# A change to a kernel

A Trainium2 kernel in raw Bass. Each change is traced through the code before it is run; then its result is given, and at the end why.

## The inputs

From the reference program:

~~~python
kernel_name = 'mk_conv_attn_hybrid_d4_conv_nchw256_r4_8990c9'
~~~

The reference program's inputs, by name, type and shape:

~~~text
x: float32 [32, 64, 16, 16]
L0_conv_dw0_w: float32 [64, 1, 3, 3]
L0_conv_dw0_s: float32 [64]
L0_conv_dw0_b: float32 [64]
L0_conv_f0_w1: float32 [128, 64, 1, 1]
L0_conv_f0_s1: float32 [128]
L0_conv_f0_b1: float32 [128]
L0_conv_f0_w2: float32 [64, 128, 1, 1]
L0_conv_f0_s2: float32 [64]
L0_conv_f0_b2: float32 [64]
L0_conv_wq: float32 [64, 64]
L0_conv_wkv: float32 [128, 64]
L0_conv_pos: float32 [1, 49, 64]
L0_conv_scale_p: float32 [1, 1, 64]
L0_conv_dwc_w: float32 [16, 1, 5, 5]
L0_conv_dwc_b: float32 [16]
L0_conv_proj_w: float32 [64, 64]
L0_conv_proj_b: float32 [64]
L0_conv_dw1_w: float32 [64, 1, 3, 3]
L0_conv_dw1_s: float32 [64]
L0_conv_dw1_b: float32 [64]
L0_conv_f1_w1: float32 [128, 64, 1, 1]
L0_conv_f1_s1: float32 [128]
L0_conv_f1_b1: float32 [128]
L0_conv_f1_w2: float32 [64, 128, 1, 1]
L0_conv_f1_s2: float32 [64]
L0_conv_f1_b2: float32 [64]
L1_conv_fc1_w: float32 [16, 64]
L1_conv_ln_g: float32 [16]
L1_conv_ln_b: float32 [16]
L1_conv_fc2_w: float32 [64, 16]
L1_conv_x_weight: float32 [1]
L2_attn_W_x: float32 [128, 64]
L2_attn_b_x: float32 [128]
L2_attn_W_slice: float32 [16, 16]
L2_attn_b_slice: float32 [16]
L2_attn_W_temp: float32 [1, 16]
L2_attn_b_temp: float32 [1]
L2_attn_W_out: float32 [64, 128]
L2_attn_b_out: float32 [64]
L2_ffn_U_i: float32 [64, 64]
L2_ffn_V_i: float32 [64, 64]
L2_ffn_b_i: float32 [64]
L2_ffn_U_f: float32 [64, 64]
L2_ffn_V_f: float32 [64, 64]
L2_ffn_b_f: float32 [64]
L2_ffn_U_c: float32 [64, 64]
L2_ffn_V_c: float32 [64, 64]
L2_ffn_b_c: float32 [64]
L2_ffn_U_o: float32 [64, 64]
L2_ffn_V_o: float32 [64, 64]
L2_ffn_b_o: float32 [64]
L3_attn_q_weight: float32 [64, 64]
L3_ffn_gate_w: float32 [64, 16]
L3_ffn_gate_b: float32 [16]
L3_ffn_w1: float32 [16, 64, 128]
L3_ffn_w2: float32 [16, 64, 128]
L3_ffn_w3: float32 [16, 128, 64]
~~~

## The kernel

This version passes the check below. Parts that the changes do not touch are left out, as marked.

~~~python
from contextlib import ExitStack
import numpy as np
import concourse.bass as bass
from concourse import mybir
ALU = mybir.AluOpType
ACT = mybir.ActivationFunctionType
AXX = mybir.AxisListType.X
F32 = mybir.dt.float32
F16 = mybir.dt.float16
BF16 = mybir.dt.bfloat16
P = 128
C = 64
B = 32
HB = B // 2
SIDE = 16
HW = SIDE * SIDE
COLS = HB * HW
TW = 512
TILES = COLS // TW
# ... lines 20 to 24 left out
HD = 16
# ... lines 26 to 58 left out
def tile_of(ap, t):
    return ap[:, bass.ds(t * TW, TW)]
# ... lines 61 to 76 left out
        def sb(name, shape, dt=F32):
            return c.enter_context(nc.sbuf_tensor(f"L{layer}_{name}", shape, dt))
        sem = c.enter_context(StageSemaphores(nc, f"L{layer}"))
        taps = sb("taps", [P, 9])
        diag = sb("diag", [P, len(PE_TAPS), P])
# ... lines 82 to 91 left out
        down_done, branch_ready, out_ready, stat_ready = (sem("down_done"), sem("branch_ready"),
                                                          sem("out_ready"), sem("stat_ready"))
        if layer == 0:
            scale_ready, weights_ready = sem("scale_ready"), sem("weights_ready")
# ... lines 96 to 276 left out
                dve.tensor_scalar(diag[:, n, :], p["ident"], taps[:, q:q + 1], None, ALU.mult)\
# ... lines 278 to 303 left out
def attention_stage(nc, m, x2):
# ... lines 305 to 313 left out
    with ExitStack() as c:
        def sb(name, shape, dt=F32):
            return c.enter_context(nc.sbuf_tensor(f"att_{name}", shape, dt))
        sem = c.enter_context(StageSemaphores(nc, "att"))
        sc, wq, wk, floor, pos, pad, xw, val = (m.att[n] for n in "sc wq wk floor pos pad xw val".split())
        bias, pad_norm = sb("bias", [P, 1]), sb("pad_norm", [P, 5, 2])
# ... lines 320 to 336 left out
        bank = m.bank
# ... lines 338 to 384 left out
        def _(pe):
# ... lines 386 to 435 left out
            def kv_mixed(G, j):
# ... lines 437 to 444 left out
                for a in range(2):
                    r = slice(SLOT * a, SLOT * (a + 1))
                    for h in range(2):
                        out = mixed_kv(j)[C * h:C * (h + 1), a * TW:a * TW + MW]
                        pe.matmul(out, kn[r, G % 2, j * P + C * h:j * P + C * (h + 1)],
                                  valm[r, j, h].rearrange("p w n -> p (w n)"), start=True, stop=False,
                                  skip_group_check=True)
                        mm = pe.matmul(out.rearrange("p (w n) -> p w n", w=W)[:, :, C:HC],
                                       pad[r, 4, C * h:C * (h + 1)],
                                       p["padind"][r, :].rearrange("p (w n) -> p w n", w=W), start=False, stop=True,
                                       skip_group_check=True)
# ... lines 456 to 536 left out
        def _(act):
# ... lines 538 to 571 left out
            def root(G):
                act.wait_ge(s["s2_ready"], G + 1)
                act.wait_ge(s["s6_ready"], G + 1)
                if G:
                    act.wait_ge(s["kn_ready"], G)
                act.activation(roots[:], norms[:], ACT.Sqrt).then_inc(s["root_ready"], 1)
# ... lines 578 to 589 left out
            def finish_run(r):
# ... lines 591 to 600 left out
                for j in range(n):
                    act.wait_ge(s["proj_done"], done + j + 1)
                    act.activation(proj[:, GU * j * P:GU * (j + 1) * P], bank[YT_BANK[j]][:], ACT.Identity,
                                   bias=bias[:, 0:1]).then_inc(s["proj_ready"], 1)
# ... lines 605 to 631 left out
        def _(dve):
            count = [0]
            def link(ins):
                count[0] += 1
                ins.then_inc(s["setup"], 1)
                dve.wait_ge(s["setup"], count[0])
# ... lines 638 to 677 left out
            def normalise(G):
# ... lines 679 to 683 left out
                dve.tensor_tensor(fk[:], roots[:, 0, 0:8], inverse[:, 0:8], ALU.mult).then_inc(s["inv_ready"], 1)
                dve.wait_ge(s["inv_ready"], 2 * G + 2)
                if G >= 2:
                    dve.wait_ge(s["kv_done"], kv_count(G - 1))
                dve.tensor_tensor(grouped(kn[:, G % 2]), grouped(cube[:, G % 2, 0]),
                                  fk[:].unsqueeze(2).broadcast_to([P, 8, C]), ALU.mult).then_inc(s["kn_ready"], 1)
# ... lines 690 to 708 left out
            def divide(G):
                dve.wait_ge(s["y_done"], kv_count(G + 1))
                ps = wide[3][:].rearrange("p (h n) -> p h n", h=2)[:, :, 0:GU * HC].rearrange(
# ... lines 712 to 716 left out
                dve.reciprocal(den[:, 1], den[:, 0]).then_inc(s["den_ready"], 1)
# ... lines 718 to 727 left out
            def add_conv(r):
# ... lines 729 to 731 left out
                for k in range(n):
                    dve.wait_ge(s["conv_done"], rounds_before(r) + k + 1)
                    y = ysum[:, 0:nu, :].rearrange("p u (h c) -> p (u h) c", h=2).rearrange(
                        "p g (d n) -> p d g n", d=HD)[:, per * k:per * (k + 1)]
# ... lines 736 to 753 left out
            mask_mixed(FULL, 0)
            cube_of(FULL + 1)
            mask_mixed(FULL, 1)
            sum2(FULL + 1)
            mask_mixed(FULL, 2)
            sum6(FULL + 1)
            mask_mixed(FULL, 3)
            normalise(FULL + 1)
            divide(FULL)
            for j in range(GU):
# ... lines 764 to 771 stand in the diff
        sem = c.enter_context(StageSemaphores(nc, "wh"))
# ... lines 773 to 889 stand in the diff
            def link(ins):
# ... lines 891 to 998 stand in the diff
    GROUPS = TILES // GT
    with ExitStack() as c:
        def sb(name, shape):
            return c.enter_context(nc.sbuf_tensor(f"{prefix}_{name}", shape, F32))
        sem = c.enter_context(StageSemaphores(nc, prefix))
        sq, dev = sb("sq", [P, GT, TW]), sb("dev", [P, 2, GT, TW])
        std, inv = sb("std", [P, GROUPS, P]), sb("inv", [P, GROUPS, P])
        s = {n: sem(n) for n in ("warm", "centred", "sq_ready", "copied", "var_done", "std_ready", "inv_ready",
                                 "spread_done", "xn_ready")}
        block = c.enter_context(nc.Block())
        bank = m.bank
        CENTRE = (0, 1)
        VAR = (2, 3)
        SPREAD = ((4, 5, 6, 7), (0, 1, 2, 3))
        @block.tensor
        def _(pe):
            def centre(t):
                if t >= 2:
                    pe.wait_ge(s["copied"], t - 1)
                pe.matmul(bank[CENTRE[t % 2]][:], p["center"], tile_of(m.xa, t), start=True, stop=True)\
                  .then_inc(s["centred"], 1)
            def variance(t):
                i, k = t // GT, t % GT
                pe.wait_ge(s["sq_ready"], t + 1)
                for q in range(4):
                    mm = pe.matmul(bank[VAR[i]][32 * q:32 * (q + 1), 0:P],
                                   p["var_rows"][:, 32 * k:32 * (k + 1)], sq[:, k, q * P:(q + 1) * P],
                                   start=(k == 0), stop=(k == GT - 1), skip_group_check=True)
                mm.then_inc(s["var_done"], 1)
            def spread(i):
                pe.wait_ge(s["inv_ready"], i + 1)
                if i:
                    pe.wait_ge(s["copied"], TILES)
                    pe.wait_ge(s["std_ready"], GROUPS)
                for k in range(GT):
                    for q in range(4):
                        r = slice(32 * q, 32 * (q + 1))
                        mm = pe.matmul(bank[SPREAD[i][q]][:, k * P:(k + 1) * P], p["spread"][r, k * P:(k + 1) * P],
                                       inv[r, i, :], start=True, stop=True)
                mm.then_inc(s["spread_done"], 1)
# ... lines 1039 to 1049 left out
        def _(act):
            act.activation(std[:, 0, 0:1], p["ident"][:, 0:1], ACT.Sqrt).then_inc(s["warm"], 1)
            act.wait_ge(s["warm"], 1)
            def root(i):
                act.wait_ge(s["var_done"], GT * (i + 1))
                act.activation(std[:, i, :], bank[VAR[i]][:, 0:P], ACT.Sqrt, bias=m.eps5[:, 0:1])\
                   .then_inc(s["std_ready"], 1)
            for t in range(TILES):
                act.wait_ge(s["copied"], t + 1)
                if t >= GT:
                    act.wait_ge(s["var_done"], t - GT + 1)
                act.activation(sq[:, t % GT, :], dev[:, t // GT, t % GT, :], ACT.Square).then_inc(s["sq_ready"], 1)
# ... lines 1062 to 1065 left out
        def _(dve):
            def copy(t):
                dve.wait_ge(s["centred"], t + 1)
                dve.tensor_copy(dev[:, t // GT, t % GT, :], bank[CENTRE[t % 2]][:]).then_inc(s["copied"], 1)
            def invert(i):
                dve.wait_ge(s["std_ready"], i + 1)
                dve.reciprocal(inv[:, i, :], std[:, i, :]).then_inc(s["inv_ready"], 1)
            def scale(i, chunks):
                dve.wait_ge(s["spread_done"], i + 1)
                dve.wait_ge(s["copied"], GT * (i + 1))
                for q in chunks:
                    dve.tensor_tensor(out_view(i, q), bank[SPREAD[i][q]].rearrange("p (k n) -> p k n", k=GT),
                                      dev[:, i, :, q * P:(q + 1) * P], ALU.mult).then_inc(s["xn_ready"], 1)
# ... lines 1079 to 1087 left out
def slice_attention_stage(nc, m):
    p = m.par
    LOG_NEG_LOG_EPS = float(np.log(-np.log(np.float32(1e-6)), dtype=np.float32))
    with ExitStack() as c:
        def sb(name, shape, dt=F32):
            return c.enter_context(nc.sbuf_tensor(f"sl_{name}", shape, dt))
# ... lines 1094 to 1096 left out
        inv, logit = sb("inv", [P, 2, TW]), sb("logit", [P, 2, TW])
# ... lines 1098 to 1110 left out
        bank = m.bank
        R = 2 * HEADS
        XP, XT, TM, LG, ET, GT, OB = bank[0], bank[1], bank[2], bank[3:5], bank[5], bank[6], bank[7]
        def run(engine, step, between=None):
# ... lines 1115 to 1127 left out
        def _(pe):
            def step(t, k, ahead, first, second, third):
# ... lines 1130 to 1141 left out
                def temperatures():
                    pe.wait_ge(s["xps_ready"], 2 * u + 3)
                    pe.wait_ge(s["iv_ready"], 2 * u + 1)
                    for h in range(2):
                        for q in range(4):
                            mm = pe.matmul(TM[32 * q:32 * (q + 1), 0:P], p["temp_rows"][:, 32 * h:32 * (h + 1)],
                                           xps[:, h, q * P:(q + 1) * P], start=(h == 0), stop=(h == 1),
                                           skip_group_check=True)
# ... lines 1150 to 1154 left out
                def spread(h):
                    pe.wait_ge(s["inv_temp"], u + 1)
                    if h:
                        pe.wait_ge(s["iv_ready"], 2 * u + 2)
                    for q in range(4):
                        mm = pe.matmul(TM[:, q * P:(q + 1) * P], p["temp_spread"][:, (4 * h + q) * P:(4 * h + q + 1) * P],
                                       temp[:], start=True, stop=True)
                    mm.then_inc(s["spread_done"], 1)
# ... lines 1163 to 1249 left out
        def _(dve):
# ... lines 1251 to 1257 left out
            def step(t, k, ahead, first, second, third):
                u = t + 1
                def tokens(h):
                    dve.wait_ge(s["gt_done"], u + 1)
                    dve.wait_ge(s["xpt_done"], 2 * u + h + 1)
                    dve.tensor_copy(xpt[:, 1 - k, :, h * P:(h + 1) * P], XT[:].rearrange("p (q n) -> p q n", q=4))\
                       .then_inc(s["xpt_ready"], 1)
# ... lines 1265 to 1310 left out
                if third:
                    dve.wait_ge(s["o_done"], t + 2)
                    xa = tile_of(m.xa, t - 1)
# ... lines 1314 to 1370 left out
        def _(pool):
# ... lines 1372 to 1381 left out
            for g, n in enumerate("gio"):
                half = 1.0 if n == "g" else 0.5
# ... lines 1384 to 1396 left out
def lstm_stage(nc, m, normed):
# ... lines 1398 to 1402 left out
    with ExitStack() as c:
        def sb(name, shape, dt=F32):
            return c.enter_context(nc.sbuf_tensor(f"ls_{name}", shape, dt))
        xn = m.xn_steps
# ... lines 1407 to 1410 left out
        sq, root, wide_root = sb("sq", [P, 2, 2 * P]), sb("root", [P, 3, 8]), sb("wide_root", [P, 2, 2 * P])
# ... lines 1412 to 1416 left out
        u, bias, vh, vl, h1, h2 = m.u, m.ls_bias, m.vh, m.vl, m.h1, m.h2
# ... lines 1418 to 1421 left out
        bank = m.bank
# ... lines 1423 to 1432 left out
        def spread(n):
            return bank[4 + 2 * n][:, 2 * P:4 * P]
# ... lines 1435 to 1615 left out
            act.sem_inc(s["q_ready"], 1)
# ... lines 1617 to 1735 left out
def sigmoid_attention_stage(nc, m):
    p = m.par
    with ExitStack() as c:
        def sb(name, shape, dt=F32):
            return c.enter_context(nc.sbuf_tensor(f"sg_{name}", shape, dt))
        sem = c.enter_context(StageSemaphores(nc, "sg"))
        x = m.xn.rearrange("p (t n) -> p t n", n=TW)
        qs = m.queries[:].rearrange("p (t n) -> p t n", n=TW)
        xn_bt = m.xn.rearrange("p (b t) -> p b t", b=HB)[:, :, HW - 16:HW]
        queries_bt = m.queries[:].rearrange("p (b t) -> p b t", b=HB)[:, :, HW - 16:HW]
        xt = sb("xt", [P, 2, TW])
# ... lines 1747 to 1753 left out
        bank = m.bank
        SB = (6, 7, 3, 2)
        @block.tensor
        def _(pe):
            def step(t, k, prepare, attend):
# ... lines 1759 to 1769 left out
                def values(b):
                    pe.wait_ge(s["att_ready"], 4 * t + 2 * b + 6)
                    for q in range(2):
                        for h in range(2):
                            mm = pe.matmul(bank[k][C * h:C * (h + 1), b * HW:(b + 1) * HW],
                                           xt[:, k, (2 * b + q) * P + C * h:(2 * b + q) * P + C * (h + 1)],
                                           att[:, 2 * b + h, q * HW:(q + 1) * HW], start=(q == 0), stop=(q == 1),
                                           skip_group_check=True)
# ... lines 1778 to 1819 left out
        def _(dve):
            dve.sem_inc(s["xt_ready"], 1)
            dve.sem_inc(s["out_ready"], 2)
            dve.wait_ge(s["q_done"], 1)
            dve.tensor_copy(queries_bt, bank[4][:, 0:2 * P].rearrange("p (b t) -> p b t", b=HB)).then_inc(s["q_ready"], 1)
            def step(t, k, prepare, attend):
# ... lines 1826 to 1829 left out
                    dve.tensor_copy(xt[:, 1 - k, :], bank[5][:]).then_inc(s["xt_ready"], 1)
                if attend:
                    dve.wait_ge(s["v_done"], 4 * t + 4 + 8)
                    xa = tile_of(m.xa, t)
                    dve.tensor_tensor(xa, bank[k][:], xa, ALU.add).then_inc(s["out_ready"], 1)
# ... lines 1835 to 1850 left out
            dve.tensor_scalar(wscale[:], top[:, 1:2], 2.0 ** 12, None, ALU.mult).then_inc(s["scale_ready"], 1)
# ... lines 1852 to 1854 left out
def route_stage(nc, m):
    p = m.par
    G = TILES * 4 * 2
    with ExitStack() as c:
        def sb(name, shape, dt=F32):
            return c.enter_context(nc.sbuf_tensor(f"ro_{name}", shape, dt))
# ... lines 1861 to 1871 left out
        bank = m.bank
# ... lines 1873 to 1921 left out
            def link(ins):
                count[0] += 1
                ins.then_inc(s["step"], 1)
                dve.wait_ge(s["step"], count[0])
# ... lines 1926 to 1954 left out
def expert_stage(nc, m):
    p = m.par
    GS = 4
    NG = TILES * E // GS
    GT = E // GS
    with ExitStack() as c:
        def sb(name, shape, dt=F32):
            return c.enter_context(nc.sbuf_tensor(f"ex_{name}", shape, dt))
# ... lines 1963 to 2053 left out
        def _(act):
            act.activation(gated[:, 0, 0:1], p["ident"][:, 0:1], ACT.Silu).then_inc(s["warm"], 1)
            act.wait_ge(s["warm"], 1)
            for n in range(TILES * E):
# ... lines 2058 to 2060 left out
                act.activation(gated[:, n % 2, :], pair_of_up(n // GS, 2 * (n % GS))[:], ACT.Silu,
                               scale=m.unscale[:, 0:1]).then_inc(s["gated_ready"], 1)
# ... lines 2063 to 2069 left out
        def _(dve):
            def hidden(n):
# ... lines 2072 to 2078 left out
                if n % E == E // 2 + 1 and t < TILES:
                    dve.wait_ge(s["xh_ready"], t)
                    dve.scalar_tensor_tensor(m.xl[:, t % 2], m.xn[:, t * TW:(t + 1) * TW], XSCALE, m.xh[:, t % 2],
                                             ALU.mult, ALU.subtract).then_inc(s["xl_ready"], 1)
            def weigh(G, r):
# ... lines 2084 to 2087 left out
                if r == 0:
                    dve.wait_ge(d_landed[G % GT], 32 * (t + 1))
# ... lines 2090 to 2109 left out
def build(nc, x, dram, out):
    m = Mem()
    m.x, m.dram, m.out = x, dram, out
    with ExitStack() as c:
        m.chunk = {n: c.enter_context(nc.sbuf_tensor(f"par_{n}", [P, widths(n)], F32)) for n in LAYOUT}
        m.xpad = c.enter_context(nc.sbuf_tensor("xpad", [P, (HB + 1) * PADI + 2 * PADW + 2], F32))
        m.xa = c.enter_context(nc.sbuf_tensor("xa", [P, COLS], F32))
        m.wide = [c.enter_context(nc.psum_tensor(f"wide{k}", [P, 2 * TW], F32)) for k in range(4)]
        m.bank = [m.wide[k // 2][:, k % 2 * TW:(k % 2 + 1) * TW] for k in range(8)]
# ... lines 2119 to 2123 left out
        m.eps5 = m.par["eps5"]
        with ExitStack() as a:
            m.att = {}
            for name, shape in (("sc", [4, P]), ("inv_sc", [P]), ("wq", [P]), ("wk", [P]), ("floor", [P]),
                                ("pos", [2, P]), ("pad", [5, P]), ("xw", [16, P]), ("val", [32, 2, C + NH])):
                m.att[name] = a.enter_context(nc.sbuf_tensor(f"att_{name}", [P] + shape, F32))
            conv_ffn_stage(nc, m, 0, m.xa)
            attention_stage(nc, m, m.xa)
        m.w12 = c.enter_context(nc.sbuf_tensor("w12", [P, 2 * E * HID], F32))
        m.w3 = c.enter_context(nc.sbuf_tensor("w3", [P, E * C], F32))
        m.stats = c.enter_context(nc.sbuf_tensor("stats", [P, HB, 6], F32))
# ... lines 2135 to 2144 stand in the diff
            setup[name] = c.enter_context(nc.sbuf_tensor(name, [P] + shape, dt))
        m.vtop, m.etop, m.vall, m.rscale = (setup[n] for n in "vtop etop vall rscale".split())
        order = list(LAYOUT["rest"])
        first = sum(LAYOUT["rest"][n] for n in order[:order.index("v_i")])
        m.recurrent = m.chunk["rest"][:, first:first + 3 * P]
        m.wtop = c.enter_context(nc.sbuf_tensor("wtop", [P, HW // 16], F32))
        m.wscale = c.enter_context(nc.sbuf_tensor("wscale", [P, 1], F32))
        m.unscale = c.enter_context(nc.sbuf_tensor("unscale", [P, 1], F32))
        m.wh, m.wl = (c.enter_context(nc.sbuf_tensor(n, [P, 2 * E * HID], F16)) for n in ("wh", "wl"))
        m.xh, m.xl = (c.enter_context(nc.sbuf_tensor(n, [P, 2, TW], F16)) for n in ("xh", "xl"))
        outer = c.enter_context(ExitStack())
        m.queries = outer.enter_context(nc.sbuf_tensor("queries", [P, COLS], F32))
        with ExitStack() as r:
# ... lines 2158 to 2161 left out
            m.u, m.vs, m.vh, m.vl, m.ls_bias = (setup[n] for n in "u vs vh vl ls_bias".split())
            m.terms, m.h1, m.h2 = (setup[n] for n in "terms h1 h2".split())
# ... lines 2164 to 2167 left out
            m.xn_steps = r.enter_context(nc.sbuf_tensor("xn_steps", [P, COLS], F32))
            lstm_stage(nc, m, m.xn.rearrange("p (b t) -> p b t", b=HB))
        sigmoid_attention_stage(nc, m)
        outer.close()
        m.route = nc.dram_tensor("route", (TILES, 2, E, TW), F32, kind="Internal").ap()
        layer_norm_stage(nc, m, "ln5", normed)
        route_stage(nc, m)
        expert_stage(nc, m)
def both(w, cols=None):
# ... lines 2177 to 2198 left out
def lay_out(v):
# ... lines 2200 to 2215 left out
    q["scale"] = rows(np.tile(v["L0_conv_scale_p"].reshape(C), 2))
# ... lines 2217 to 2256 left out
    half = (i[:, None] // C == np.arange(32)[None, :] % 2)
    tile = np.arange(32)[None, :] // 2
    q["var_rows"] = np.concatenate([(half & (tile == k)) / f(C) for k in range(4)], 1).astype(f)
    q["spread"] = np.tile(np.concatenate([(half & (tile == k)).T.astype(f) for k in range(4)], 1), (4, 1))
# ... lines 2261 to 2321 left out
~~~

## The check

Each version is built for the chip and then run in the instruction-level simulator with its race detector on. The run must end, and the outputs must be finite and agree with the reference within bounds. A version can fail by a data race, a semaphore race, a deadlock, NaN or inf, wrong values, a read of memory that it has not written, or a refusal by the build. The simulator fills memory that was never written with NaN and refuses most reads of bytes that still belong to an earlier tile. The race detector takes semaphore waits and drains, with what follows from them, as order. Queue order serves between TensorE's matmuls and transposes, except in the row-tile case below; on another engine it does not order a compute instruction's write after an earlier compute instruction's read, whatever the distance. It also counts as data races, when nothing orders them, two engines on one PSUM bank and 32-partition quadrant, reads included; two matmuls from different row tiles of one tiling mode into one bank and quadrant; and two Pool instructions in which different Q7 cores both read or both write the same 16 partitions, the cores being counted from each operand's start partition. A wait on an engine's compute instruction covers its earlier compute instructions. Most reads of SBUF or PSUM bytes last written under another tensor's name are refused, padding included.

## Change 1, to the kernel above

~~~diff
--- before.py
+++ after.py
@@ -764,8 +764,11 @@
                 mask_mixed(FULL + 1, j)
             divide(FULL + 1)
             add_conv(2)
-def whiten_stage(nc, m):
+def two_halves(v):
+    return v.rearrange("p (h n) -> p h n", h=2)
+def whiten_stage(nc, m, out_view):
     p = m.par
+    GT = 4
     with ExitStack() as c:
         def sb(name, shape, dt=F32):
             return c.enter_context(nc.sbuf_tensor(f"wh_{name}", shape, dt))
@@ -773,117 +776,183 @@
         mv = sb("mv", [P, HB, 2])
         st = sb("st", [P, 2, HB])
         gst = sb("gst", [P, 2, HB])
-        gvar, a, b, bc, xv, tmp = (sb(n, [P, HB]) for n in ("gvar", "a", "b", "bc", "xv", "tmp"))
+        gvar, a, b, bc, xv, tmp, square_a = (sb(n, [P, HB]) for n in ("gvar", "a", "b", "bc", "xv", "tmp", "square_a"))
         sums = sb("sums", [P, 4])
         scal = sb("scal", [P, 8])
         h = sb("h", [HB, 8, 2 * HD])
         hs = sb("hs", [HB, 4, 2])
         hT = sb("hT", [2 * HD, HB])
         gate = sb("gate", [P, HB])
-        xc = sb("xc", [P, 2, TW])
-        xt = sb("xt", [P, 2, TW])
-        zero = sb("zero", [P, P])
-        gram = sb("gram", [P, P])
-        half = sb("half", [P, C])
-        sigma = sb("sigma", [P, P])
-        pw = sb("pw", [P, 4, P])
-        wP = sb("wP", [P, P])
-        ga, gb = sb("ga", [P, HB]), sb("gb", [P, HB])
-        rest = sb("rest", [P, 4, TW])
-        names = ("dve_step act_step st_ready pair_done var_ready std_ready sums_ready fold_done mu_ready xm_done "
-                 "xv_ready fc1_done hvar_ready hstd_ready hrelu_ready turn_done ht_ready fc2_done sig_ready "
-                 "centre_ready xc_ready xt_done xt_ready gram_done tile_gram mask_ready folded trace_in trace_done "
-                 "sig_mat prod_done pw_ready wp_ready gate_ready x_ready rest_ready app_done out_ready "
-                 "scale_ready").split()
+        xt = sb("xt", [P, 4, TW])
+        gram = sb("gram", [P, C])
+        sigma, diag = sb("sigma", [P, P]), sb("diag", [P, P])
+        ps, qs = sb("ps", [P, 2, P]), sb("qs", [P, 2, P])
+        half_p, wP = sb("half_p", [P, P]), sb("wP", [P, P])
+        ga, gb, shift = sb("ga", [P, HB]), sb("gb", [P, HB]), sb("shift", [P, 1])
+        rest = sb("rest", [P, TILES, TW])
+        sq, dev = sb("sq", [P, GT, TW]), sb("dev", [P, TILES, TW])
+        std, inv = sb("std", [P, 2, P]), sb("inv", [P, 2, P])
+        names = ("dve_step st_ready pair_done var_ready std_ready sums_ready fold_done xv_ready fc1_done mu_ready "
+                 "xm_done hvar_ready hstd_ready hrelu_ready turn_done ht_ready fc2_done sig_ready scale_ready "
+                 "xc_ready xt_done xt_ready gram_done gram_copied folded trace_in trace_done p_ready pair_product "
+                 "q_ready cube_done wp_ready shift_done shift_ready gate_ready rest_ready app_done out_ready "
+                 "centred sq_ready copied var_done root_ready inv_ready spread_done xn_ready").split()
         s = {n: sem(n) for n in names}
         block = c.enter_context(nc.Block())
         bank = m.bank
+        SPREAD = ((6, 7, 6, 7), (0, 1, 2, 3))
         @block.tensor
         def _(pe):
-            pe.sem_inc(s["tile_gram"], 2)
-            pe.sem_inc(s["xt_done"], 2)
+            def tokens(t):
+                pe.wait_ge(s["xc_ready"], 2 * t + 2)
+                if t >= 4:
+                    pe.wait_ge(s["xt_ready"], t - 3)
+                for q in range(4):
+                    mm = pe.transpose(bank[t % 4][:, q * P:(q + 1) * P], tile_of(m.xn, t)[:, q * P:(q + 1) * P],
+                                      p["ident"])
+                mm.then_inc(s["xt_done"], 1)
+            def products(t):
+                pe.wait_ge(s["xt_ready"], t + 1)
+                for q in range(4):
+                    for n in range(2):
+                        o = xt[:, t % 4, q * P + C * n:q * P + C * (n + 1)]
+                        mm = pe.matmul(bank[7][C * n:C * (n + 1), 0:C], o, o, start=(t == 0 and q == 0),
+                                       stop=(t == TILES - 1 and q == 3), skip_group_check=True)
+                mm.then_inc(s["gram_done"], 1)
             pe.wait_ge(s["st_ready"], 1)
-            pe.matmul(bank[0][:, 0:2 * HB], p["pair"], st[:], start=True, stop=True).then_inc(s["pair_done"], 1)
+            pe.matmul(bank[4][:, 0:2 * HB], p["pair"], st[:], start=True, stop=True).then_inc(s["pair_done"], 1)
             pe.wait_ge(s["sums_ready"], 1)
-            pe.matmul(bank[1][:, 0:2], p["fold"], sums[:, 0:2], start=True, stop=True).then_inc(s["fold_done"], 1)
-            pe.matmul(bank[2][0:HB, 0:2 * HD], xv[:], p["fc1"], start=True, stop=True).then_inc(s["fc1_done"], 1)
+            pe.matmul(bank[4][:, 0:1], p["fold"], sums[:, 0:1], start=True, stop=True).then_inc(s["fold_done"], 1)
+            tokens(0)
+            tokens(1)
+            pe.wait_ge(s["xv_ready"], 1)
+            pe.matmul(bank[5][:, 0:1], p["fold"], sums[:, 1:2], start=True, stop=True).then_inc(s["fold_done"], 1)
+            pe.matmul(bank[6][0:HB, 0:2 * HD], xv[:], p["fc1"], start=True, stop=True).then_inc(s["fc1_done"], 1)
+            tokens(2)
+            tokens(3)
+            products(0)
+            products(1)
             pe.wait_ge(s["mu_ready"], 1)
-            pe.matmul(bank[3][:, 0:1], p["mean"], sums[:, 3:4], start=True, stop=True).then_inc(s["xm_done"], 1)
+            pe.matmul(bank[5][:, 0:1], p["mean"], sums[:, 3:4], start=True, stop=True).then_inc(s["xm_done"], 1)
+            tokens(4)
+            tokens(5)
+            products(2)
+            products(3)
+            tokens(6)
+            tokens(7)
+            products(4)
             pe.wait_ge(s["hrelu_ready"], 1)
-            pe.transpose(bank[2][0:2 * HD, 0:HB], h[:, 7, :], p["ident"][0:HB, 0:HB]).then_inc(s["turn_done"], 1)
+            pe.transpose(bank[6][0:2 * HD, 0:HB], h[:, 7, :], p["ident"][0:HB, 0:HB]).then_inc(s["turn_done"], 1)
+            products(5)
             pe.wait_ge(s["ht_ready"], 1)
-            pe.matmul(bank[4][:, 0:HB], p["fc2"][0:2 * HD, :], hT[:], start=True, stop=True)\
+            pe.matmul(bank[6][:, 0:HB], p["fc2"][0:2 * HD, :], hT[:], start=True, stop=True)\
               .then_inc(s["fc2_done"], 1)
-            pe.matmul(bank[7][:, 0:P], zero[:], zero[:], start=True, stop=False, skip_group_check=True)
-            with pe.Fori(0, TILES // 2) as i:
-                for k in range(2):
-                    t = 2 * i + k
-                    pe.wait_ge(s["xc_ready"], 2 * t + 2)
-                    pe.wait_ge(s["xt_ready"], t + 1)
-                    for q in range(4):
-                        mm = pe.transpose(bank[5 + k][:, q * P:(q + 1) * P], xc[:, k, q * P:(q + 1) * P], p["ident"])
-                    mm.then_inc(s["xt_done"], 1)
-                for k in range(2):
-                    t = 2 * i + k
-                    pe.wait_ge(s["xt_ready"], t + 3)
-                    for q in range(4):
-                        o = xt[:, k, q * P:(q + 1) * P]
-                        mm = pe.matmul(bank[7][:, 0:P], o, o, start=False, stop=False, skip_group_check=True)
-                    mm.then_inc(s["tile_gram"], 1)
-            pe.matmul(bank[7][:, 0:P], zero[:], zero[:], start=False, stop=True, skip_group_check=True)\
-              .then_inc(s["gram_done"], 1)
-            pe.wait_ge(s["mask_ready"], 1)
-            pe.matmul(bank[0][:, 0:P], p["fold"], gram[:], start=True, stop=True).then_inc(s["folded"], 1)
+            products(6)
+            products(7)
+            pe.wait_ge(s["gram_copied"], 1)
+            pe.matmul(bank[0][:, 0:C], p["fold"], gram[:], start=True, stop=True).then_inc(s["folded"], 1)
             pe.wait_ge(s["trace_in"], 1)
             pe.matmul(bank[1][:, 0:1], p["group16"], sums[:, 2:3], start=True, stop=True).then_inc(s["trace_done"], 1)
             for n in range(2):
-                pe.wait_ge(s["pw_ready"], 4 * n + 1)
-                pe.matmul(bank[2][:, 0:P], pw[:, 0, :], pw[:, 0, :], start=True, stop=True).then_inc(s["prod_done"], 1)
-                pe.wait_ge(s["pw_ready"], 4 * n + 2)
-                pe.matmul(bank[3][:, 0:P], pw[:, 1, :], pw[:, 0, :], start=True, stop=True).then_inc(s["prod_done"], 1)
-                pe.wait_ge(s["pw_ready"], 4 * n + 3)
-                pe.matmul(bank[4][:, 0:P], pw[:, 2, :], sigma[:], start=True, stop=True).then_inc(s["prod_done"], 1)
+                pe.wait_ge(s["p_ready"], n + 1)
+                pe.matmul(bank[2][:, 0:2 * P], ps[:, 0, :], ps[:].rearrange("p a n -> p (a n)"), start=True, stop=True)\
+                  .then_inc(s["pair_product"], 1)
+                pe.wait_ge(s["q_ready"], n + 1)
+                pe.matmul(bank[3][:, 0:P], qs[:, 0, :], qs[:, 1, :], start=True, stop=True).then_inc(s["cube_done"], 1)
+            def apply(t):
+                if t >= 2:
+                    pe.wait_ge(s["out_ready"], t - 1)
+                pe.matmul(bank[t % 2][:], wP[:], tile_of(m.xn, t), start=True, stop=True).then_inc(s["app_done"], 1)
+            def centre(t):
+                pe.wait_ge(s["out_ready"], t + 1)
+                if t >= 2:
+                    pe.wait_ge(s["copied"], t - 1)
+                    pe.wait_ge(s["sq_ready"], t - 1)
+                pe.matmul(bank[2 + t % 2][:], p["center"], tile_of(m.xa, t), start=True, stop=True)\
+                  .then_inc(s["centred"], 1)
+            def variance(t):
+                i, k = t // GT, t % GT
+                pe.wait_ge(s["sq_ready"], t + 1)
+                for q in range(4):
+                    mm = pe.matmul(bank[4 + i][32 * q:32 * (q + 1), 0:P],
+                                   p["var_rows"][:, 32 * k:32 * (k + 1)], sq[:, k, q * P:(q + 1) * P],
+                                   start=(k == 0), stop=(k == GT - 1), skip_group_check=True)
+                mm.then_inc(s["var_done"], 1)
+            def spread(i, q):
+                if i == 0 and q >= 2:
+                    pe.wait_ge(s["xn_ready"], q - 1)
+                else:
+                    pe.wait_ge(s["inv_ready"], i + 1)
+                if i:
+                    pe.wait_ge(s["copied"], TILES)
+                r = slice(32 * q, 32 * (q + 1))
+                for k in range(GT):
+                    mm = pe.matmul(bank[SPREAD[i][q]][:, k * P:(k + 1) * P], p["spread"][r, k * P:(k + 1) * P],
+                                   inv[r, i, :], start=True, stop=True)
+                mm.then_inc(s["spread_done"], 1)
             pe.wait_ge(s["wp_ready"], 1)
-            with pe.Fori(0, TILES // 4) as i:
-                for k in range(4):
-                    t = 4 * i + k
-                    pe.wait_ge(s["x_ready"], 2 * t + 2)
-                    pe.wait_ge(s["out_ready"], t + 1)
-                    pe.matmul(bank[k + 1][:], wP[:], tile_of(m.xn, t), start=True, stop=True)\
-                      .then_inc(s["app_done"], 1)
+            pe.matmul(bank[4][:, 0:1], wP[:], scal[:, 2:3], start=True, stop=True).then_inc(s["shift_done"], 1)
+            apply(0)
+            apply(1)
+            for t in range(TILES):
+                centre(t)
+                if t + 2 < TILES:
+                    apply(t + 2)
+                if t == 0:
+                    pe.wait_ge(s["shift_ready"], 1)
+                if t:
+                    variance(t - 1)
+                if t == 5:
+                    spread(0, 0)
+                    spread(0, 1)
+            spread(0, 2)
+            variance(TILES - 1)
+            spread(0, 3)
+            for q in range(4):
+                spread(1, q)
         @block.scalar
         def _(act):
-            act.sem_inc(s["xt_ready"], 2)
+            def to_sbuf(t):
+                act.wait_ge(s["xt_done"], t + 1)
+                if t >= 4:
+                    act.wait_ge(s["gram_done"], t - 3)
+                act.activation(xt[:, t % 4, :], bank[t % 4][:], ACT.Copy).then_inc(s["xt_ready"], 1)
+            def square(t):
+                act.wait_ge(s["centred"], t + 1)
+                if t >= GT:
+                    act.wait_ge(s["var_done"], t - GT + 1)
+                act.activation(sq[:, t % GT, :], bank[2 + t % 2][:], ACT.Square).then_inc(s["sq_ready"], 1)
+            def root(i):
+                act.wait_ge(s["var_done"], GT * (i + 1))
+                act.activation(std[:, i, :], bank[4 + i][:, 0:P], ACT.Sqrt, bias=m.eps5[:, 0:1])\
+                   .then_inc(s["root_ready"], 1)
             act.wait_ge(s["var_ready"], 1)
             act.activation(a[:], gvar[:], ACT.Sqrt).then_inc(s["std_ready"], 1)
+            to_sbuf(0)
+            to_sbuf(1)
+            to_sbuf(2)
+            to_sbuf(3)
             act.wait_ge(s["xm_done"], 1)
-            act.activation(scal[:, 0:1], bank[3][:, 0:1], ACT.Sqrt).then_inc(s["scale_ready"], 1)
+            act.activation(scal[:, 0:1], bank[5][:, 0:1], ACT.Sqrt).then_inc(s["scale_ready"], 1)
+            to_sbuf(4)
             act.wait_ge(s["hvar_ready"], 1)
             act.activation(hs[:, 2, :], hs[:, 1, :], ACT.Sqrt).then_inc(s["hstd_ready"], 1)
+            to_sbuf(5)
+            to_sbuf(6)
+            to_sbuf(7)
             act.activation(scal[:, 1:2], p["x_weight"], ACT.Sigmoid).then_inc(s["sig_ready"], 1)
             act.wait_ge(s["fc2_done"], 1)
-            act.activation(gate[:], bank[4][:, 0:HB], ACT.Sigmoid).then_inc(s["sig_ready"], 1)
-            with act.Fori(0, TILES // 2) as i:
-                for k in range(2):
-                    t = 2 * i + k
-                    act.wait_ge(s["xt_done"], t + 3)
-                    act.wait_ge(s["tile_gram"], t + 1)
-                    act.activation(xt[:, k, :], bank[5 + k][:], ACT.Copy).then_inc(s["xt_ready"], 1)
-            with act.Fori(0, HB // 4) as i:
-                for k in range(4):
-                    n = 4 * i + k
-                    act.activation(m.xn[:, bass.ds(n * HW, HW)], m.xa[:, bass.ds(n * HW, HW)], ACT.Identity,
-                                   scale=a[:, bass.ds(n, 1)], bias=b[:, bass.ds(n, 1)]).then_inc(s["x_ready"], 1)
+            act.activation(gate[:], bank[6][:, 0:HB], ACT.Sigmoid).then_inc(s["sig_ready"], 1)
             act.wait_ge(s["gate_ready"], 1)
-            with act.Fori(0, TILES // 4) as i:
-                for k in range(4):
-                    t = 4 * i + k
-                    act.wait_ge(s["out_ready"], t + 1)
-                    for q in range(2):
-                        n = 2 * t + q
-                        act.activation(rest[:, k, q * HW:(q + 1) * HW], m.xa[:, bass.ds(n * HW, HW)], ACT.Identity,
-                                       scale=ga[:, bass.ds(n, 1)], bias=gb[:, bass.ds(n, 1)])\
-                           .then_inc(s["rest_ready"], 1)
+            for n in range(HB):
+                act.activation(rest[:, n // 2, (n % 2) * HW:(n % 2 + 1) * HW], m.xa[:, n * HW:(n + 1) * HW], ACT.Identity,
+                               scale=ga[:, n:n + 1], bias=gb[:, n:n + 1]).then_inc(s["rest_ready"], 1)
+            act.activation(hs[:, 0, :], hs[:, 1, :], ACT.Sqrt).then_inc(s["hstd_ready"], 1)
+            for t in range(TILES):
+                square(t)
+                if t == GT:
+                    root(0)
+            root(1)
         @block.vector
         def _(dve):
             count = [0]
@@ -891,108 +960,141 @@
                 count[0] += 1
                 ins.then_inc(s["dve_step"], 1)
                 dve.wait_ge(s["dve_step"], count[0])
-            dve.sem_inc(s["out_ready"], 4)
+            def two(v):
+                return v.rearrange("p (h j) -> p h j", h=2)
+            def over16(v):
+                return v.unsqueeze(2).broadcast_to([HB, 2, HD])
+            def centred(t):
+                for q in range(2):
+                    n = 2 * t + q
+                    dve.tensor_scalar(m.xn[:, n * HW:(n + 1) * HW], m.xa[:, n * HW:(n + 1) * HW], a[:, n:n + 1],
+                                      bc[:, n:n + 1], ALU.mult, ALU.add).then_inc(s["xc_ready"], 1)
             for n in range(HB):
                 ins = dve.bn_aggr(mv[:, n, :], m.stats[:, n, :])
             link(ins)
             mean_c, var_c = mv[:, :, 0], mv[:, :, 1]
-            dve.memset(zero[:], 0.0)
-            link(dve.tensor_copy(st[:, 0, :], mean_c))
+            dve.tensor_copy(st[:, 0, :], mean_c)
             link(dve.tensor_tensor(tmp[:], mean_c, mean_c, ALU.mult))
             dve.tensor_tensor(st[:, 1, :], tmp[:], var_c, ALU.add).then_inc(s["st_ready"], 1)
             dve.wait_ge(s["pair_done"], 1)
-            link(dve.tensor_copy(gst[:].rearrange("p a b -> p (a b)"), bank[0][:, 0:2 * HB]))
+            link(dve.tensor_copy(gst[:].rearrange("p a b -> p (a b)"), bank[4][:, 0:2 * HB]))
             link(dve.tensor_tensor(tmp[:], gst[:, 0, :], gst[:, 0, :], ALU.mult))
             link(dve.tensor_tensor(gvar[:], gst[:, 1, :], tmp[:], ALU.subtract))
-            link(dve.tensor_scalar(gvar[:], gvar[:], 0.0, None, ALU.max))
-            dve.tensor_scalar(gvar[:], gvar[:], 1e-5, None, ALU.add).then_inc(s["var_ready"], 1)
+            dve.tensor_scalar(gvar[:], gvar[:], 0.0, 1e-5, ALU.max, ALU.add).then_inc(s["var_ready"], 1)
             dve.wait_ge(s["std_ready"], 1)
             link(dve.reciprocal(a[:], a[:]))
+            dve.tensor_tensor(tmp[:], a[:], mean_c, ALU.mult)
             link(dve.scalar_tensor_tensor(b[:], gst[:, 0, :], -1.0, a[:], ALU.mult, ALU.mult))
-            link(dve.tensor_tensor(tmp[:], a[:], a[:], ALU.mult))
-            link(dve.scalar_tensor_tensor(xv[:], tmp[:], float(HW) / (HW - 1), var_c, ALU.mult, ALU.mult))
-            link(dve.tensor_tensor(tmp[:], a[:], mean_c, ALU.mult))
             link(dve.tensor_tensor(tmp[:], tmp[:], b[:], ALU.add))
-            link(dve.tensor_reduce(sums[:, 0:1], tmp[:], AXX, ALU.add))
-            dve.tensor_reduce(sums[:, 1:2], xv[:], AXX, ALU.add).then_inc(s["sums_ready"], 1)
+            dve.tensor_reduce(sums[:, 0:1], tmp[:], AXX, ALU.add).then_inc(s["sums_ready"], 1)
+            link(dve.tensor_tensor(square_a[:], a[:], a[:], ALU.mult))
             dve.wait_ge(s["fold_done"], 1)
-            link(dve.tensor_scalar(scal[:, 2:3], bank[1][:, 0:1], 1.0 / B, None, ALU.mult))
-            dve.tensor_scalar(sums[:, 3:4], bank[1][:, 1:2], 1.0 / B, None, ALU.mult).then_inc(s["mu_ready"], 1)
-            dve.tensor_scalar(bc[:], b[:], scal[:, 2:3], None, ALU.subtract).then_inc(s["centre_ready"], 1)
-            def two(v):
-                return v.rearrange("p (h j) -> p h j", h=2)
-            def over16(v):
-                return v.unsqueeze(2).broadcast_to([HB, 2, HD])
+            link(dve.tensor_scalar(scal[:, 2:3], bank[4][:, 0:1], 1.0 / B, None, ALU.mult))
+            link(dve.tensor_scalar(bc[:], b[:], scal[:, 2:3], None, ALU.subtract))
+            centred(0)
+            centred(1)
+            link(dve.scalar_tensor_tensor(xv[:], square_a[:], float(HW) / (HW - 1), var_c, ALU.mult, ALU.mult))
+            dve.tensor_reduce(sums[:, 1:2], xv[:], AXX, ALU.add).then_inc(s["xv_ready"], 1)
+            centred(2)
+            centred(3)
+            dve.wait_ge(s["fold_done"], 2)
+            dve.tensor_scalar(sums[:, 3:4], bank[5][:, 0:1], 1.0 / B, None, ALU.mult).then_inc(s["mu_ready"], 1)
             dve.wait_ge(s["fc1_done"], 1)
-            link(dve.tensor_copy(h[:, 0, :], bank[2][0:HB, 0:2 * HD]))
+            link(dve.tensor_copy(h[:, 0, :], bank[6][0:HB, 0:2 * HD]))
             link(dve.tensor_reduce(hs[:, 0, :], two(h[:, 0, :]), AXX, ALU.add))
+            centred(4)
             link(dve.tensor_scalar(hs[:, 0, :], hs[:, 0, :], 1.0 / HD, None, ALU.mult))
             link(dve.tensor_tensor(two(h[:, 1, :]), two(h[:, 0, :]), over16(hs[:, 0, :]), ALU.subtract))
             link(dve.tensor_tensor(h[:, 2, :], h[:, 1, :], h[:, 1, :], ALU.mult))
             link(dve.tensor_reduce(hs[:, 1, :], two(h[:, 2, :]), AXX, ALU.add))
             dve.tensor_scalar(hs[:, 1, :], hs[:, 1, :], 1.0 / HD, 1e-5, ALU.mult, ALU.add).then_inc(s["hvar_ready"], 1)
+            centred(5)
+            centred(6)
             dve.wait_ge(s["hstd_ready"], 1)
             link(dve.reciprocal(hs[:, 3, :], hs[:, 2, :]))
             link(dve.tensor_tensor(two(h[:, 3, :]), two(h[:, 1, :]), over16(hs[:, 3, :]), ALU.mult))
             link(dve.tensor_tensor(h[:, 4, :], h[:, 3, :], p["ln_g"][0:HB, :], ALU.mult))
             link(dve.tensor_tensor(h[:, 5, :], h[:, 4, :], p["ln_b"][0:HB, :], ALU.add))
             dve.tensor_scalar(h[:, 7, :], h[:, 5, :], 0.0, None, ALU.max).then_inc(s["hrelu_ready"], 1)
+            centred(7)
             dve.wait_ge(s["turn_done"], 1)
-            dve.tensor_copy(hT[:], bank[2][0:2 * HD, 0:HB]).then_inc(s["ht_ready"], 1)
-            dve.wait_ge(s["centre_ready"], 1)
-            with dve.Fori(0, TILES // 2) as i:
-                for k in range(2):
-                    t = 2 * i + k
-                    dve.wait_ge(s["xt_done"], t + 1)
-                    for q in range(2):
-                        n = 2 * t + q
-                        dve.tensor_scalar(xc[:, k, q * HW:(q + 1) * HW], m.xa[:, bass.ds(n * HW, HW)],
-                                          a[:, bass.ds(n, 1)], bc[:, bass.ds(n, 1)], ALU.mult, ALU.add)\
-                           .then_inc(s["xc_ready"], 1)
+            dve.tensor_copy(hT[:], bank[6][0:2 * HD, 0:HB]).then_inc(s["ht_ready"], 1)
             dve.wait_ge(s["scale_ready"], 1)
             link(dve.reciprocal(scal[:, 3:4], scal[:, 0:1]))
-            dve.wait_ge(s["sig_ready"], 2)
-            link(dve.tensor_scalar(scal[:, 4:5], scal[:, 1:2], -1.0, 1.0, ALU.mult, ALU.add))
-            link(dve.tensor_tensor(scal[:, 5:6], scal[:, 4:5], scal[:, 3:4], ALU.mult))
-            link(dve.tensor_scalar(gate[:], gate[:], scal[:, 5:6], None, ALU.mult))
-            link(dve.tensor_tensor(ga[:], gate[:], a[:], ALU.mult))
-            link(dve.tensor_scalar(ga[:], ga[:], 1.0, None, ALU.add))
-            dve.tensor_tensor(gb[:], gate[:], b[:], ALU.mult).then_inc(s["gate_ready"], 1)
-            dve.wait_ge(s["gram_done"], 1)
-            dve.tensor_tensor(gram[:], bank[7][:, 0:P], p["group16"], ALU.mult).then_inc(s["mask_ready"], 1)
+            def weights_of_gate():
+                dve.wait_ge(s["sig_ready"], 2)
+                link(dve.tensor_scalar(scal[:, 4:5], scal[:, 1:2], -1.0, 1.0, ALU.mult, ALU.add))
+                link(dve.tensor_tensor(scal[:, 5:6], scal[:, 4:5], scal[:, 3:4], ALU.mult))
+                link(dve.tensor_scalar(gate[:], gate[:], scal[:, 5:6], None, ALU.mult))
+                dve.tensor_tensor(gb[:], gate[:], b[:], ALU.mult)
+                link(dve.tensor_tensor(ga[:], gate[:], a[:], ALU.mult))
+                dve.tensor_scalar(ga[:], ga[:], 1.0, None, ALU.add).then_inc(s["gate_ready"], 1)
+            dve.wait_ge(s["gram_done"], TILES)
+            dve.tensor_copy(gram[:], bank[7][:, 0:C]).then_inc(s["gram_copied"], 1)
             dve.wait_ge(s["folded"], 1)
-            link(dve.tensor_copy(pw[:, 3, :], bank[0][:, 0:P]))
-            link(dve.tensor_tensor(half[:], pw[:, 3, 0:C], pw[:, 3, C:P], ALU.add))
-            link(dve.tensor_tensor(sigma[:].rearrange("p (h n) -> p h n", h=2),
-                                   half[:].unsqueeze(1).broadcast_to([P, 2, C]),
-                                   p["group16"].rearrange("p (h n) -> p h n", h=2), ALU.mult))
-            link(dve.tensor_scalar(sigma[:], sigma[:], 1e-5, None, ALU.mult))
+            link(dve.scalar_tensor_tensor(two_halves(sigma[:]), bank[0][:, 0:C].unsqueeze(1).broadcast_to([P, 2, C]),
+                                          1e-5, two_halves(p["group16"]), ALU.mult, ALU.mult))
             link(dve.scalar_tensor_tensor(sigma[:], p["ident"], 1.0 / (B * HW), sigma[:], ALU.mult, ALU.add))
-            link(dve.tensor_tensor(pw[:, 3, :], sigma[:], p["ident"], ALU.mult))
-            dve.tensor_reduce(sums[:, 2:3], pw[:, 3, :], AXX, ALU.add).then_inc(s["trace_in"], 1)
+            link(dve.tensor_tensor(diag[:], sigma[:], p["ident"], ALU.mult))
+            dve.tensor_reduce(sums[:, 2:3], diag[:], AXX, ALU.add).then_inc(s["trace_in"], 1)
             dve.wait_ge(s["trace_done"], 1)
             link(dve.reciprocal(scal[:, 6:7], bank[1][:, 0:1]))
-            link(dve.tensor_scalar(sigma[:], sigma[:], scal[:, 6:7], None, ALU.mult))
-            link(dve.tensor_scalar(pw[:, 3, :], sigma[:], 1.5, None, ALU.mult))
-            dve.scalar_tensor_tensor(pw[:, 0, :], p["ident"], -0.5, pw[:, 3, :], ALU.mult, ALU.add)\
-               .then_inc(s["pw_ready"], 1)
+            link(dve.tensor_scalar(ps[:, 1, :], sigma[:], scal[:, 6:7], 1.5, ALU.mult, ALU.mult))
+            dve.scalar_tensor_tensor(ps[:, 0, :], p["ident"], -0.5, ps[:, 1, :], ALU.mult, ALU.add)\
+               .then_inc(s["p_ready"], 1)
+            weights_of_gate()
             for n in range(2):
-                dve.wait_ge(s["prod_done"], 3 * n + 1)
-                dve.tensor_copy(pw[:, 1, :], bank[2][:, 0:P]).then_inc(s["pw_ready"], 1)
-                dve.wait_ge(s["prod_done"], 3 * n + 2)
-                dve.tensor_copy(pw[:, 2, :], bank[3][:, 0:P]).then_inc(s["pw_ready"], 1)
-                dve.wait_ge(s["prod_done"], 3 * n + 3)
-                link(dve.tensor_scalar(pw[:, 3, :], bank[4][:, 0:P], 1.5, None, ALU.mult))
-                link(dve.scalar_tensor_tensor(pw[:, 0, :], pw[:, 0, :], -0.5, pw[:, 3, :], ALU.mult, ALU.add))
-                dve.sem_inc(s["pw_ready"], 2)
-            dve.tensor_scalar(wP[:], pw[:, 0, :], scal[:, 1:2], None, ALU.mult).then_inc(s["wp_ready"], 1)
-            with dve.Fori(0, TILES // 4) as i:
-                for k in range(4):
-                    t = 4 * i + k
-                    dve.wait_ge(s["app_done"], t + 1)
-                    dve.wait_ge(s["rest_ready"], 2 * t + 2)
-                    dve.tensor_tensor(tile_of(m.xa, t), bank[k + 1][:], rest[:, k, :], ALU.add)\
-                       .then_inc(s["out_ready"], 1)
+                dve.wait_ge(s["p_ready"], n + 1)
+                link(dve.tensor_scalar(half_p[:], ps[:, 0, :], -0.5, None, ALU.mult))
+                if n:
+                    link(dve.tensor_scalar(half_p[:], half_p[:], scal[:, 1:2], None, ALU.mult))
+                dve.wait_ge(s["pair_product"], n + 1)
+                dve.tensor_copy(qs[:].rearrange("p a n -> p (a n)"), bank[2][:, 0:2 * P]).then_inc(s["q_ready"], 1)
+                dve.wait_ge(s["cube_done"], n + 1)
+                if n:
+                    dve.scalar_tensor_tensor(wP[:], bank[3][:, 0:P], scal[:, 1:2], half_p[:], ALU.mult, ALU.add)\
+                       .then_inc(s["wp_ready"], 1)
+                else:
+                    dve.tensor_tensor(ps[:, 0, :], bank[3][:, 0:P], half_p[:], ALU.add).then_inc(s["p_ready"], 1)
+            def add(t):
+                dve.wait_ge(s["app_done"], t + 1)
+                dve.wait_ge(s["rest_ready"], 2 * t + 2)
+                dve.scalar_tensor_tensor(tile_of(m.xa, t), bank[t % 2][:], shift[:, 0:1], rest[:, t, :], ALU.add, ALU.add)\
+                   .then_inc(s["out_ready"], 1)
+            def copy(t):
+                dve.wait_ge(s["centred"], t + 1)
+                dve.tensor_copy(dev[:, t, :], bank[2 + t % 2][:]).then_inc(s["copied"], 1)
+            def invert(i):
+                dve.wait_ge(s["root_ready"], i + 1)
+                dve.reciprocal(inv[:, i, :], std[:, i, :]).then_inc(s["inv_ready"], 1)
+            def scale(i, q):
+                dve.wait_ge(s["spread_done"], 4 * i + q + 1)
+                if i == 0 and q == 0:
+                    dve.wait_ge(s["copied"], GT)
+                if i and q == 0:
+                    dve.wait_ge(s["copied"], TILES)
+                dve.tensor_tensor(out_view(i, q), bank[SPREAD[i][q]].rearrange("p (k n) -> p k n", k=GT),
+                                  dev[:, GT * i:GT * (i + 1), q * P:(q + 1) * P], ALU.mult).then_inc(s["xn_ready"], 1)
+            dve.wait_ge(s["shift_done"], 1)
+            dve.tensor_copy(shift[:], bank[4][:, 0:1]).then_inc(s["shift_ready"], 1)
+            dve.wait_ge(s["shift_ready"], 1)
+            add(0)
+            add(1)
+            for t in range(TILES):
+                if t == 5:
+                    invert(0)
+                if t == 7:
+                    scale(0, 2)
+                copy(t)
+                if t + 2 < TILES:
+                    add(t + 2)
+                if t == 5:
+                    scale(0, 0)
+                    scale(0, 1)
+            scale(0, 3)
+            invert(1)
+            for q in range(4):
+                scale(1, q)
 def layer_norm_stage(nc, m, prefix, out_view):
     p = m.par
     GT = 4
@@ -2135,10 +2237,9 @@
         setup = {}
         conv_ffn_stage(nc, m, 1, m.xa, m.stats)
         m.xn = m.xpad[:, 0:COLS]
-        whiten_stage(nc, m)
         def normed(i, q):
             return m.xn.rearrange("p (k n) -> p k n", n=TW)[:, 4 * i:4 * i + 4, q * P:(q + 1) * P]
-        layer_norm_stage(nc, m, "ln2", normed)
+        whiten_stage(nc, m, normed)
         CH = 8 * HB
         m.vrow = nc.dram_tensor("vrow", (1, P), F32, kind="Internal").ap()
         for name, shape, dt in (("vtop", [1], F32), ("etop", [1], F32), ("vall", [P], F32), ("rscale", [3], F32)):
~~~

### Trace

1. The hunks in order.
 - Helper `two_halves`; `whiten_stage` takes `out_view` and `GT = 4`.
 - Allocations: `xc`, `zero`, `pw` and `half` go. `xt` grows to 4 slots and `rest` to 8. `diag`, `ps`, `qs`, `half_p`, `shift`, `square_a`, `sq`, `dev`, `std` and `inv` arrive, with a new semaphore list.
 - PE: unrolled transposes into banks 0 to 3, gram in bank 7, small products in banks 4, 5 and 6. The iteration uses banks 2 and 3, apply banks 0 and 1, centre banks 2 and 3, variance banks 4 and 5, and spread banks 6, 7, 6, 7 then 0 to 3.
 - ACT: `to_sbuf`, gate, `rest`, `square` and `root`.
 - DVE: `centred` writes `m.xn`; then come the iteration, `add`, `copy`, `invert` and `scale`.
 - `build`: the separate "ln2" norm is folded into whitening.

2. Transposes and gram. `centred(t)` increments `xc_ready` twice, and `tokens(t)` waits for `2 * t + 2`. For t=4, bank 0 is rewritten after `xt_ready` 1, which is `to_sbuf(0)`. `to_sbuf(4)` rewrites slot 0 after `gram_done` 1, which is `products(0)`. At t=7 the waits are `xt_ready` 4 and `gram_done` 4. The slots close.
 Does `start=(t == 0 and q == 0)` for n=0 and then n=1 clear a neighbour? n=0 writes partitions 0-63 and n=1 writes 64-127. The Trainium skill's PSUM page limits the clearing to the quadrants written, so both starts are needed and harmless.

3. Small banks. Bank 4 holds the pair product and then a fold. The fold waits for `sums_ready`, which DVE raises after its linked read of bank 4. Bank 5 takes the second fold, and the mean product waits for `mu_ready`, raised by the instruction that read the fold. Bank 6: the turn waits for `hrelu_ready`, after the read of fc1, and fc2 waits for `ht_ready`, raised by the read of the turn. In bank 0, the fold of `gram` follows `products(7)`, which waited for `xt_ready` 8, so ACT's reads are over.

4. Iteration. n=0: `p_ready` 1, `pair_product` 1, `q_ready` 1, `cube_done` 1, then `p_ready` 2. n=1: PE waits for `p_ready` 2 and rewrites bank 2. DVE's read of bank 2 was its `qs` copy, before `p_ready` 2. `wp_ready` ends it. The linked writes of `half_p` precede their reads. With P = 1.5·Σ-0.5·I, `ps[:, 0]` against the pair gives P² and 1.5·P·Σ, whose product is 1.5·P³Σ, and `half_p` supplies -0.5·P. The algebra closes.

5. Do the moved scratch accesses stay ordered? ACT writes `hs[:, 0, :]` after `gate_ready`, and DVE's reads of it were linked well before. The extra `hstd_ready` increment takes it to 2, and the only wait needs 1, long passed. `square_a` is linked before `xv` reads it.

6. Apply and add. `apply(2)` waits for `out_ready` 1, so bank 0 has been read by `add(0)`. `add(t)` waits for `rest_ready` 2t+2, so ACT has finished reading that tile of `xa`. The shift product in bank 4 is copied under `shift_ready`, which PE awaits at t=0 before `variance(0)` at t=1. This closes.

7. Centre, square and copy are the new meeting of three engines on banks 2 and 3. PE:
 `pe.matmul(bank[2 + t % 2][:], p["center"], ...).then_inc(s["centred"], 1)`.
 ACT: `act.wait_ge(s["centred"], t + 1)`, then `act.activation(sq[:, t % GT, :], bank[2 + t % 2][:], ACT.Square)`.
 DVE: `dve.wait_ge(s["centred"], t + 1)`, then `dve.tensor_copy(dev[:, t, :], bank[2 + t % 2][:])`.
 Does anything put one reader before the other? For t=0 both read bank 2, all 128 partitions, after `centred` 1. `square(0)` waits only for that. `copy(0)` follows `add(1)`, which waits for `app_done` 2 and `rest_ready` 4; neither comes from a square. The next ordering is `centre(2)`, which waits for `copied` 1 and `sq_ready` 1. That holds back PE's write, not one read against the other.
 Middle trip, t=4: ACT adds `var_done` 1, which rests on `square(0)`, and `copy(4)` waits for `centred` 5. Nothing orders `square(4)` against `copy(4)`.
 Last trip, t=7: `scale(0, 2)` precedes `copy(7)` and waits for `spread_done` 3, which PE raises after `variance(6)`, hence after `square(6)`, not after `square(7)`. Bank 3 is again open to both.
 The old norm squared `dev` after `copied`, so only DVE read the centre bank. The new one reads PSUM from both engines. The check counts two engines on one bank and quadrant as a race, reads included. The PSUM page likewise reports ScalarE read with VectorE read raising `PSUM_COLLISION`.

8. Could a deadlock come first? At t=5 DVE runs `invert(0)`, needing `root_ready` 1. That needs `var_done` 4, from `variance(3)` at PE's t=4, and `sq_ready` 4 is available. `scale(0, 0)` needs `spread_done` 1, and PE reaches it after `variance(4)`, which needs `sq_ready` 5, also free. At t=7 DVE's `scale(0, 2)` waits for `spread(0, 2)`, behind `centre(7)` (`copied` 6, raised at t=5) and `variance(6)` (`square(6)`, needing `centred` 7). `spread(0, 3)` needs `variance(7)`, thus `square(7)`, not `copy(7)`. `spread(1, 0)` needs `inv_ready` 2 and `copied` 8, both issued by DVE without waiting on it. No cycle.

9. Row tiles in spread: bank 6 gets row tile 0 and later row tile 2. `spread(0, 2)` waits for `xn_ready` 1, raised by `scale(0, 0)`, which itself waited for `spread_done` 1. Bank 7 closes through `xn_ready` 2. Banks 0 to 3 each take one row tile, after `copied` 8 and `inv_ready` 2, the latter implying all squares.

10. Build rules. The new DVE instructions take at most one tensor from PSUM; `shift` lies in SBUF. `bank[2][:, 0:2 * P]` is half a bank. SBUF grows by tens of KiB, and the total cannot be formed, since `PADI` and `LAYOUT` are left out. `m.xn` is a view of `xpad`, written by `centred` before PE reads it. No refusal shows.

11. Weighing: arithmetic, waits and row tiles hold up. The unordered ACT and DVE reads of one centre bank are present from t=0 and depend on no lucky schedule, since the detector goes by order. The forecast is a data race reported on bank 2 between `square(0)` and `copy(0)`; an unseen space refusal is the smaller risk.

Verdict before the run: it fails with a data race (chance of passing: 4 in 100).

### Result

The version failed with a data race.

~~~text
PsumBankConflict: PSUM bank conflict (core 0): Activation READ(wide1) and the earlier DVE READ(wide1) both use PSUM bank 2, partitions 0-31, and nothing orders them: the earlier instruction is DVE instruction #383 and engine Activation is only synchronized with DVE instructions through #381.
Prior Instruction I-3117 : DVE TensorCopy wait:S[wh_centred]>=1 out=[dt.float32@wh_dev_set:[[4096, 128], [1, 512]]] in=[dt.float32@wide1_set:[[1024, 128], [1, 512]]]  update:S[wh_copied]++1
Current Instruction I-2944 : ACT Activation wait:S[wh_centred]>=1 out=[dt.float32@wh_sq_set:[[2048, 128], [1, 512]]] in=[dt.float32@wide1_set:[[1024, 128], [1, 512]], 0, 1, 0] func=ActivationFunctionType.Square  update:S[wh_sq_ready]++1
~~~

## Trying a fix

Step 7 found this: I-2944 is `square(0)`, I-3117 `copy(0)`, both reading bank 2 of `wide1` after `wh_centred` 1; #381 against #383 is the missing order. A wait for `copied` in `square` supplies it for every `t` while keeping the PSUM source.

~~~diff
--- before.py
+++ after.py
@@ -919,5 +919,5 @@
                 act.activation(xt[:, t % 4, :], bank[t % 4][:], ACT.Copy).then_inc(s["xt_ready"], 1)
             def square(t):
-                act.wait_ge(s["centred"], t + 1)
+                act.wait_ge(s["copied"], t + 1)
                 if t >= GT:
                     act.wait_ge(s["var_done"], t - GT + 1)
~~~

`copied` t+1 implies `centred` t+1, and `centre(t + 2)` still waits for both readers. The new risk is a cycle: at t=7 `scale(0, 2)` precedes `copy(7)`, but it needs only `spread(0, 2)`, behind `variance(6)` and thus `copy(6)`; `variance(7)` comes afterwards. `root(0)` needs `copy(4)`, issued before `invert(0)`. A second fault in the later scaling is the smaller risk. Chance of passing: 88 in 100.

The patched version passed the check.

The run confirms the diagnosis and that the added order closes no cycle; the patched version was not run on a chip. The patch cures the fault, since `square(t)` now starts only after `copy(t)` has finished. It gives up the overlap of those two reads, which was the fault itself. PE's next write of the bank still needs an order after the square, because `copied` does not cover the square's read. `variance(t - 2)`, ahead of `centre(t)` in PE's queue, already waits for the same `sq_ready` count, so the wait in `centre` repeats it. No other printed place needs mending.

## Why change 1 failed

Two readers of one PSUM bank and quadrant on different engines need an order between them. The check counts reads, and the Trainium skill's PSUM page measured ScalarE read with VectorE read raising `PSUM_COLLISION`, mostly with wrong data. Before the change, ACT squared `dev` in SBUF after `copied`, so only DVE read the centre bank. On a chip the same error would be expected if the two reads overlap in time.

The trace in hindsight. The forecast was right. Step 7 decided it, by asking what orders the two readers of one bank and finding that `centre(2)` "holds back PE's write, not one read against the other". Step 11 named the reported pair and bank.

Step 10 left the SBUF total open; the failing version built and ran as far as the conflict, which settles that doubt. Step 8's finding of no deadlock holds too: the patched version waits for more than the failing one, and its run ended. It also passed with the arithmetic and the row-tile waits of steps 4 and 9 untouched.

To carry over. When ScalarE and VectorE both read a matmul result straight from PSUM in one bank and quadrant, look for an order, by a wait or a chain of waits, between the two reads themselves. Waiting for both before the next matmul orders only the write.
